# A change to a kernel

A Trainium2 kernel in Tile for eight cores. Each change is traced through the code before it is run; then its result is given, and at the end why.

## The inputs

From the reference program:

~~~python
kernel_name = 'mk_audio_tower_d1_tok_audfeat512_r4_2c1d9d'
~~~

The reference program's inputs, by name, type and shape, before any split over the cores:

~~~text
x: bfloat16 [8, 32, 750]
L0_tok_W_ve: bfloat16 [128, 32]
L0_tok_b_ve: bfloat16 [128]
L0_tok_W_lin: bfloat16 [128, 128]
L0_tok_b_lin: bfloat16 [128]
L0_attn_gamma: bfloat16 [128]
L0_attn_w_qkv: bfloat16 [128, 1536]
L0_attn_temperature: bfloat16 [8, 1, 1]
L0_attn_w_out: bfloat16 [512, 128]
L0_ffn_Wr: bfloat16 [128, 8]
L0_ffn_br: bfloat16 [8]
L0_ffn_W1: bfloat16 [8, 128, 512]
L0_ffn_b1: bfloat16 [8, 512]
L0_ffn_W2: bfloat16 [8, 512, 128]
L0_ffn_b2: bfloat16 [8, 128]
~~~

## The kernel

This version passes the check below.

~~~python
import math
import concourse.bass as bass
import concourse.tile as tile
from concourse import mybir
from concourse.libnrt import (
    PhysicalAddress,
    get_dma_mask_from_physical,
    logical_to_physical_core_id,
)
BF = mybir.dt.bfloat16
F32 = mybir.dt.float32
ACT = mybir.ActivationFunctionType
OP = mybir.AluOpType
AX = mybir.AxisListType
T = 750
J = 6
PV = 125
D = 128
E = 8
def input_shard_spec():
    return {"x": (("core_a", "core_b", "hbm"), None, None)}
def root_route(arm):
    node = arm.node_id_4
    base = arm.logical - arm.logical % 8
    root = logical_to_physical_core_id(base, node, trn_type="TRN2")
    mine = arm.pa.phys
    mask = get_dma_mask_from_physical(mine, root)
    pa = PhysicalAddress.from_phys(root, node_id=node)
    total = 0
    for r in range(8):
        ph = logical_to_physical_core_id(base + r, node, trn_type="TRN2")
        total += bin(get_dma_mask_from_physical(ph, root)).count("1")
    return pa, mask, total
def kernel(tc: tile.TileContext, ins: dict, outs: list) -> None:
    nc = tc.nc
    x = ins["x"]
    w_ve, b_ve = ins["L0_tok_W_ve"], ins["L0_tok_b_ve"]
    w_lin, b_lin = ins["L0_tok_W_lin"], ins["L0_tok_b_lin"]
    gamma, w_qkv = ins["L0_attn_gamma"], ins["L0_attn_w_qkv"]
    temp, w_out = ins["L0_attn_temperature"], ins["L0_attn_w_out"]
    w_r, b_r = ins["L0_ffn_Wr"], ins["L0_ffn_br"]
    w1, b1, w2, b2 = ins["L0_ffn_W1"], ins["L0_ffn_b1"], ins["L0_ffn_W2"], ins["L0_ffn_b2"]
    out = outs[0][:, :, :]
    b_ve, b_lin, gamma, b_r = b_ve[:], b_lin[:], gamma[:], b_r[:]
    temp, w_r, w1, b1, w2, b2, w_out = temp[:, :, :], w_r[:, :], w1[:, :, :], b1[:, :], w2[:, :, :], b2[:, :], w_out[:, :]
    with (
        tc.sbuf_pool(name="sb", bufs=1) as sb,
        tc.sbuf_pool(name="wk", bufs=8) as wk,
        tc.tile_pool(name="dr", bufs=1, space=bass.MemoryType.DRAM) as dr,
        tc.psum_pool(name="pacc", bufs=1) as pacc,
        tc.psum_pool(name="pl", bufs=2) as pl,
        tc.psum_pool(name="pu", bufs=4) as pu,
        tc.manual_schedule(engines={mybir.EngineType.PE, mybir.EngineType.Activation, mybir.EngineType.DVE,
                                    mybir.EngineType.Pool, mybir.EngineType.SP}),
    ):
        def unit(dt=F32):
            return pu.tile([128, 512 if dt == F32 else 1024], dt, name="u", tag="u")
        def lunit():
            return pl.tile([128, 512], F32, name="l", tag="l")
        nc.scalar.preload_act_table_set("natural_log_exp_and_others")
        xx = sb.tile([128, T], BF, name="xx")
        S = sb.tile([128, T], BF, name="S")
        wlin = sb.tile([128, 128], BF, name="wlin")
        wve = sb.tile([128, 4, 32], BF, name="wve")
        bcol = sb.tile([128, 2], BF, name="bcol")
        wqkv = sb.tile([128, 1536], BF, name="wqkv")
        gam = sb.tile([128, 1], BF, name="gam")
        tmp = sb.tile([128, 4], BF, name="tmp")
        wout = sb.tile([128, 4, 130], BF, name="wout")
        wr = sb.tile([128, 8], BF, name="wr")
        brb = sb.tile([128, 8], BF, name="brb")
        w1t = sb.tile([128, E, 512], BF, name="w1t")
        w1b = sb.tile([128, E, 512], BF, name="w1b")
        w2t = sb.tile([128, E, 4, 128], BF, name="w2t")
        b2t = sb.tile([24, 3, 128], BF, name="b2t")
        nc.sync.dma_start(out=xx[64:96, :], in_=x[0, :, :])
        nc.sync.dma_start(out=xx[96:128, :], in_=x[0, :, :])
        nc.sync.dma_start(out=wlin[:], in_=w_lin[:, :])
        nc.sync.dma_start(out=wve[:], in_=w_ve[:, :].unsqueeze(1).broadcast_to([128, 4, 32]))
        nc.sync.dma_start(out=S[0:32, :], in_=x[0, :, :])
        nc.sync.dma_start(out=S[32:64, 1:T], in_=x[0, :, 0:T - 1])
        nc.sync.dma_start(out=wout[:, :, 0:128], in_=w_out.rearrange("(p r) n -> r p n", r=128))
        nc.sync.dma_start(out=wqkv[:], in_=w_qkv[:, :])
        tv = temp.rearrange("(p r) a b -> r (a b p)", r=2)
        nc.sync.dma_start(out=tmp[0:64, :], in_=tv[0:1, :].broadcast_to([64, 4]))
        nc.sync.dma_start(out=tmp[64:128, :], in_=tv[1:2, :].broadcast_to([64, 4]))
        w1v = w1.rearrange("e d f -> d e f")
        w2v = w2.rearrange("e (p c) d -> p e c d", c=4)
        for q in (slice(0, 4), slice(4, 8)):
            nc.sync.dma_start(out=w1t[0:127, q, :], in_=w1v[0:127, q])
            nc.sync.dma_start(out=w1b[0:127, q, :], in_=w1v[127:128, q].broadcast_to([127, 4, 512]))
            if q.start == 0:
                nc.sync.dma_start(out=w1t[127:128, :, :], in_=b1.unsqueeze(0))
                nc.sync.dma_start(out=wr[:], in_=w_r)
                nc.sync.dma_start(out=brb[:], in_=b_r.unsqueeze(0).broadcast_to([128, 8]))
            nc.sync.dma_start(out=w2t[:, q, :, :], in_=w2v[:, q])
        ones = sb.tile([128, 128], BF, name="ones")
        nc.vector.memset(ones[:], 1.0)
        idc = sb.tile([128, 256], BF, name="idc")
        ident = idc[:, 0:128]
        nc.gpsimd.affine_select(out=ident, in_=ones[:], pattern=[[-1, 128]], compare_op=OP.is_equal,
                                fill=0.0, base=0, channel_multiplier=1)
        c9 = sb.tile([128, 1], F32, name="c9")
        nc.vector.memset(c9[:], 0.9)
        scol = sb.tile([128, 1], F32, name="scol")
        for i, v in enumerate((0.05, -0.05, -0.005, 0.005)):
            nc.vector.memset(scol[32 * i:32 * i + 32, :], v)
        lnb = sb.tile([128, 3], F32, name="lnb")
        nc.vector.memset(lnb[:, 0:1], 10.0 * math.log(2.0))
        nc.vector.memset(lnb[:, 1:2], 20.0 * math.log(2.0))
        nc.vector.memset(lnb[:, 2:3], 1e-5)
        nc.vector.tensor_scalar(idc[:, 128:256], ident, -1.0 / 128, None, OP.add)
        nc.gpsimd.dma_start(out=bcol[:, 0:1], in_=b_ve.unsqueeze(1))
        nc.gpsimd.dma_start(out=bcol[:, 1:2], in_=b_lin.unsqueeze(1))
        nc.gpsimd.dma_start(out=gam[:], in_=gamma.unsqueeze(1))
        orow = sb.tile([1, 384], BF, name="orow")
        nc.gpsimd.memset(orow[:], 1.0)
        nc.gpsimd.memset(b2t[:], 0.0)
        for i in range(3):
            nc.sync.dma_start(out=b2t[i::3, i, :], in_=b2)
        cwp = sb.tile([128, 2, E, 3], BF, name="cwp")
        xhT = sb.tile([128, 2, 375], BF, name="xhT")
        nc.gpsimd.memset(xhT[96:128], 1.0)
        osb = sb.tile([128, J, 128], BF, name="osb")
        nc.gpsimd.memset(osb[96:128], 0.0)
        gamf = sb.tile([128, 1], F32, name="gamf")
        nc.gpsimd.tensor_copy(gamf[:], gam[:])
        land = sb.tile([128, 8, 2, 384], BF, name="land")
        nc.gpsimd.memset(land[:], 0.0)
        for e in range(E):
            nc.gpsimd.tensor_sub(w1t[0:127, e, :], w1t[0:127, e, :], w1b[0:127, e, :])
        accA = pacc.tile([128, 512], F32, name="accA")
        accB = pacc.tile([128, 512], F32, name="accB")
        def warm(n):
            for _ in range(n):
                nc.tensor.matmul(accB[:, 384:512], lhsT=ones[:], rhs=ones[:], start=not wst, stop=True,
                                 skip_group_check=True)
                wst.append(1)
        wst = []
        warm(24)
        z0 = sb.tile([128, 1], F32, name="z0")
        nc.scalar.mul(z0[96:128, :], xx[96:128, T - 2:T - 1], -100.0)
        zz = sb.tile([128, 1], F32, name="zz")
        nc.scalar.activation(zz[96:128, :], xx[96:128, T - 1:T], ACT.Identity, scale=110.0, bias=z0[96:128, :])
        pt = unit()
        nc.tensor.matmul(pt[:, 0:256], lhsT=wlin[:], rhs=idc[:], start=True, stop=True)
        wlT = sb.tile([128, 256], BF, name="wlT")
        nc.scalar.copy(wlT[:], pt[:, 0:256])
        warm(5)
        pb = unit()
        nc.tensor.matmul(pb[0:1, 0:256], lhsT=bcol[:, 0:1], rhs=wlT[:], start=True, stop=False)
        nc.tensor.matmul(pb[0:1, 0:256], lhsT=bcol[:, 1:2], rhs=idc[:], start=False, stop=True)
        pw = unit()
        nc.tensor.matmul(pw[:, 0:256], lhsT=wve[:].rearrange("a b c -> a (b c)"), rhs=wlT[:], start=True, stop=True)
        brow = sb.tile([1, 2, 128], BF, name="brow")
        nc.scalar.copy(brow[:].rearrange("a k n -> a (k n)"), pb[0:1, 0:256])
        wc = sb.tile([128, 256], BF, name="wc")
        nc.scalar.mul(wc[:], pw[:, 0:256], scol[:])
        def bias3(i):
            return brow[:, i].unsqueeze(1).broadcast_to([1, 3, 128])
        y0 = sb.tile([128, 1], F32, name="y0")
        nc.vector.tensor_scalar(y0[64:96, :], xx[64:96, 0:1], 10.0, None, OP.mult)
        nc.vector.tensor_scalar(S[64:96, 0:1], xx[64:96, 0:1], 10.0, None, OP.mult)
        nc.vector.tensor_tensor_scan(S[64:96, 1:T], c9[64:96, :].broadcast_to([32, T - 1]), xx[64:96, 0:T - 1],
                                     y0[64:96, :], OP.mult, OP.add)
        nc.scalar.copy(S[32:64, 0:1], S[0:32, 0:1])
        H = T // 2
        nc.vector.tensor_tensor_scan(S[96:128, H:T][:, ::-1], c9[96:128, :].broadcast_to([32, H]),
                                     xx[96:128, H:T][:, ::-1], zz[96:128, :], OP.mult, OP.add)
        nc.vector.tensor_tensor_scan(S[96:128, 0:H][:, ::-1], c9[96:128, :].broadcast_to([32, H]),
                                     xx[96:128, 0:H][:, ::-1], S[96:128, H:H + 1], OP.mult, OP.add)
        Sv = S[:].rearrange("k (g p j) -> k g j p", g=2, j=3)
        junk = sb.tile([128, 128], BF, name="junk")
        wvT = sb.tile([128, 4, 128], BF, name="wvT")
        def at(t_, j):
            return t_[j // 3][:, (j % 3) * 128:(j % 3 + 1) * 128]
        def av(g, j):
            if g == 0 or j == 1:
                return accA[0:PV, (j if g == 0 else 3) * 128:(j if g == 0 else 3) * 128 + 128]
            return accB[0:PV, (j // 2) * 128:(j // 2) * 128 + 128]
        hc = [lunit(), lunit()]
        ss = sb.tile([128, J], F32, name="ss")
        vm = sb.tile([128, J], F32, name="vm")
        vl = sb.tile([128, J], F32, name="vl")
        r1 = sb.tile([128, J], F32, name="r1")
        xn = sb.tile([128, J, 128], BF, name="xn")
        st = sb.tile([128, 4, 6], F32, name="st")
        mv = sb.tile([128, 4, 2], F32, name="mv")
        cps = unit()
        k = 1e-24 / 128
        warm(6)
        def hmm(tile_of, col, g, last):
            for jj in range(3):
                nc.tensor.matmul(tile_of(g, jj), lhsT=Sv[:, g, jj, :],
                                 rhs=wc[:, col:col + 128], start=False, stop=last and jj == 2, skip_group_check=True)
        def rms(g):
            js = slice(3 * g, 3 * g + 3)
            nc.scalar.activation(vl[0:PV, js], vm[0:PV, js], ACT.Ln, scale=float(2.0 ** 40))
            nc.scalar.activation(r1[0:PV, js], vl[0:PV, js], ACT.Exp, scale=-0.5, bias=lnb[0:PV, 1:2])
        def norm(g):
            js = slice(3 * g, 3 * g + 3)
            nc.vector.tensor_tensor(xn[0:PV, js, :], hc[g][0:PV, 0:384].rearrange("a (b c) -> a b c", b=3),
                                    r1[0:PV, js].unsqueeze(2).broadcast_to([PV, 3, 128]), OP.mult)
        def second_moment(g):
            for j in range(3 * g, 3 * g + 3):
                nc.tensor.matmul(cps[:, 0:128], lhsT=xn[0:PV, j, :], rhs=xn[0:PV, j, :], start=j == 3, stop=j == 2)
        def xn_transpose(g):
            for j in range(3 * g, 3 * g + 3):
                nc.tensor.transpose(xps[:, j * 128:j * 128 + PV], xn[0:PV, j, :], idc[0:PV, 0:PV])
        xnT = sb.tile([128, 2, 3, PV], BF, name="xnT")
        xps = unit(BF)
        for g in (1, 0):
            nc.tensor.matmul(hc[g][0:PV, 0:384], lhsT=orow[:, 0:PV], rhs=bias3(1), start=True, stop=False,
                             skip_group_check=True)
            hmm(lambda g, j: hc[g][0:PV, j * 128:j * 128 + 128], 128, g, True)
        pv = unit(BF)
        for p in range(4):
            nc.tensor.transpose(pv[:, p * 128:(p + 1) * 128], wqkv[:, 1024 + p * 128:1024 + (p + 1) * 128], ident)
        for t_, n in ((accB, 2), (accA, 4)):
            nc.tensor.matmul(t_[0:PV, 0:128 * n], lhsT=orow[:, 0:PV],
                             rhs=brow[:, 0].unsqueeze(1).broadcast_to([1, n, 128]), start=True, stop=False,
                             skip_group_check=True)
        hmm(av, 0, 1, False)
        for jj in range(3):
            nc.scalar.activation(junk[0:PV], hc[1][0:PV, jj * 128:jj * 128 + 128], ACT.Square,
                                 accum_out=ss[0:PV, jj:jj + 1])
        nc.vector.bn_stats(st[0:PV, 0, :], hc[0][0:PV, 0:128])
        nc.vector.bn_stats(st[0:PV, 1, :], hc[0][0:PV, 128:256])
        nc.vector.tensor_scalar(vm[0:PV, 3:6], ss[0:PV, 0:3], 1.0 / 128, 1e-5 * k, OP.mult, OP.max)
        rms(1)
        for jj in range(2, 3):
            nc.vector.bn_stats(st[0:PV, jj, :], hc[0][0:PV, jj * 128:jj * 128 + 128])
        for jj in range(3):
            nc.vector.bn_aggr(mv[0:PV, jj, :], st[0:PV, jj, :])
        nc.vector.tensor_scalar(vm[0:PV, 0:3], mv[0:PV, 0:3, 1], 1e-5 * k, None, OP.max)
        rms(0)
        nc.scalar.copy(wvT[:].rearrange("a b c -> a (b c)"), pv[:, 0:512])
        norm(1)
        norm(0)
        warm(16)
        second_moment(1)
        xn_transpose(1)
        warm(3)
        second_moment(0)
        xn_transpose(0)
        warm(3)
        cmat = sb.tile([128, 128], BF, name="cmat")
        nc.vector.tensor_scalar(cmat[:], cps[:, 0:128], gamf[:], None, OP.mult)
        ck = [unit(), unit()]
        for i in range(2):
            nc.tensor.matmul(ck[i][:, 0:256], lhsT=cmat[:], rhs=wqkv[:, 512 + 256 * i:768 + 256 * i], start=True,
                             stop=True)
        cq = unit()
        nc.tensor.matmul(cq[:], lhsT=cmat[:], rhs=wqkv[:, 0:512], start=True, stop=True)
        cwk = sb.tile([128, 512], BF, name="cwk")
        cwq = sb.tile([128, 512], BF, name="cwq")
        pk = [sb.tile([128, 256], BF, name=f"pk{i}") for i in range(2)]
        prod = sb.tile([128, 512], BF, name="prod")
        nc.scalar.mul(cwk[:, 0:256], ck[0][:, 0:256], gamf[:])
        nc.vector.tensor_scalar(cwk[:, 256:512], ck[1][:, 0:256], gamf[:], None, OP.mult)
        nc.scalar.mul(cwq[:], cq[:], gamf[:])
        for i in range(2):
            q = slice(256 * i, 256 * i + 256)
            nc.vector.tensor_tensor(pk[i][:], wqkv[:, 512 + 256 * i:768 + 256 * i],
                                    cwk[:, q], OP.mult)
        wsum = sb.tile([128, 4], F32, name="wsum")
        for p in range(4):
            nc.scalar.activation(junk[:], wout[:, p, 0:128], ACT.Identity, scale=1.0 / 128, accum_out=wsum[:, p:p + 1])
        nc.scalar.copy(wout[:, :, 128], wsum[:])
        expt = sb.tile([128, 4], F32, name="expt")
        nc.scalar.activation(expt[:], tmp[:], ACT.Exp)
        gp = unit()
        warm(4)
        for h in range(8):
            p, r = h // 2, h % 2
            nc.tensor.matmul(gp[r * 64:(r + 1) * 64, p * 64:(p + 1) * 64], lhsT=wqkv[:, h * 64:(h + 1) * 64],
                             rhs=cwk[:, h * 64:(h + 1) * 64], start=p == 0, stop=False, skip_group_check=True)
        nr = unit()
        kv = [t_[:].rearrange("q (p r e) -> q r p e", r=2, e=64) for t_ in pk]
        for s_ in range(2):
            for r in range(2):
                nc.tensor.matmul(nr[r * 64:(r + 1) * 64, s_ * 128:s_ * 128 + 128], lhsT=ones[:, 0:64],
                                 rhs=kv[s_][:, r], start=s_ == 0, stop=s_ == 1, skip_group_check=True)
        warm(8)
        hmm(av, 0, 0, False)
        nm = sb.tile([128, 260], F32, name="nm")
        nl = sb.tile([128, 260], F32, name="nl")
        rn = sb.tile([128, 260], F32, name="rn")
        t1 = sb.tile([128, 4, 64], F32, name="t1")
        qs = sb.tile([128, 4], F32, name="qs")
        mx = sb.tile([128, 4], F32, name="mx")
        ea = sb.tile([128, 4, 64], F32, name="ea")
        sm = sb.tile([128, 4], F32, name="sm")
        rs = sb.tile([128, 4], F32, name="rs")
        en = sb.tile([128, 4, 64], BF, name="en")
        hv = [slice(0, 128), slice(128, 256)]
        pp = [slice(0, 2), slice(2, 4)]
        qv = slice(256, 260)
        for s_ in range(2):
            nc.vector.tensor_scalar(nm[:, hv[s_]], nr[:, hv[s_]], 1e-24, None, OP.max)
        nc.vector.tensor_tensor(prod[:, 0:512], wqkv[:, 0:512], cwq[:], OP.mult)
        for p in range(4):
            nc.tensor.matmul(gp[:, 256 + p:257 + p], lhsT=prod[:, p * 128:(p + 1) * 128], rhs=ones[:, 0:1],
                             start=False, stop=p == 3, skip_group_check=True)
        nc.vector.tensor_scalar(nm[:, qv], gp[:, qv], 1e-24, None, OP.max)
        for v_ in hv:
            nc.scalar.activation(nl[:, v_], nm[:, v_], ACT.Ln, scale=float(2.0 ** 20))
        for v_ in hv:
            nc.scalar.activation(rn[:, v_], nl[:, v_], ACT.Exp, scale=-0.5, bias=lnb[:, 0:1])
        nc.scalar.activation(nl[:, qv], nm[:, qv], ACT.Ln, scale=float(2.0 ** 20))
        nc.scalar.activation(rn[:, qv], nl[:, qv], ACT.Exp, scale=-0.5, bias=lnb[:, 0:1])
        nc.scalar.copy(xnT[:].rearrange("a g j p -> a (g j) p"),
                       xps[:, 0:768].rearrange("a (b c) -> a b c", b=J)[:, :, 0:PV])
        hT = [lunit(), lunit()]
        hT2 = unit()
        for t_, g in ((hT[0], 0), (hT2, 0), (hT[1], 1)):
            nc.tensor.matmul(t_[:, 0:375], lhsT=brow[:, 1], rhs=orow[:, 0:375], start=True, stop=False,
                             skip_group_check=True)
            nc.tensor.matmul(t_[:, 0:375], lhsT=wc[:, 128:256], rhs=Sv[:, g], start=False, stop=False,
                             skip_group_check=True)
        for s_ in range(2):
            c = slice(128 * s_, 128 * s_ + 128)
            nc.vector.tensor_tensor(t1[:, pp[s_]].rearrange("a b c -> a (b c)"), gp[:, c], rn[:, c], OP.mult)
        for s_ in range(2):
            nc.vector.tensor_reduce(mx[:, pp[s_]], t1[:, pp[s_]], AX.X, OP.max)
        nc.vector.scalar_tensor_tensor(qs[:], rn[:, 256:260], 8.0, expt[:], OP.mult, OP.mult)
        for p in (0, 1):
            nc.vector.tensor_scalar(t1[:, p], t1[:, p], mx[:, p:p + 1], qs[:, p:p + 1], OP.subtract, OP.mult)
        nc.vector.tensor_tensor(t1[:, 2:4], t1[:, 2:4], mx[:, 2:4].unsqueeze(2).broadcast_to([128, 2, 64]),
                                OP.subtract)
        nc.scalar.activation(ea[:, 0:2], t1[:, 0:2], ACT.Exp)
        for p in (2, 3):
            nc.scalar.activation(ea[:, p], t1[:, p], ACT.Exp, scale=qs[:, p:p + 1])
        for s_ in range(2):
            nc.vector.tensor_reduce(sm[:, pp[s_]], ea[:, pp[s_]], AX.X, OP.add)
            nc.vector.reciprocal(rs[:, pp[s_]], sm[:, pp[s_]])
            nc.vector.tensor_tensor(en[:, pp[s_]], ea[:, pp[s_]],
                                    rs[:, pp[s_]].unsqueeze(2).broadcast_to([128, 2, 64]), OP.mult)
        warm(32)
        u_ps = [unit(), unit()]
        um = sb.tile([128, 4, 130], BF, name="um")
        for s_ in range(2):
            if s_ == 1:
                warm(3)
            for p in (2 * s_, 2 * s_ + 1):
                for r in range(2):
                    q = slice(r * 64, (r + 1) * 64)
                    nc.tensor.matmul(u_ps[s_][q, (p % 2) * 130:(p % 2) * 130 + 129], lhsT=en[q, p, :],
                                     rhs=wout[q, p, 0:129], start=p % 2 == 0, stop=p % 2 == 1, skip_group_check=True)
            uv = u_ps[s_][:, 0:260].rearrange("a (b c) -> a b c", b=2)[:, :, 0:129]
            if s_ == 0:
                nc.scalar.copy(um[:, pp[s_], 0:129], uv)
            else:
                nc.vector.tensor_copy(um[:, pp[s_], 0:129], uv)
        warm(3)
        m_ps = unit()
        for p in range(4):
            nc.tensor.matmul(m_ps[:, 0:129], lhsT=wvT[:, p, :], rhs=um[:, p, 0:129], start=p == 0, stop=p == 3)
        mc = sb.tile([128, 128], BF, name="mc")
        mm = sb.tile([128, 128], BF, name="mm")
        nc.vector.tensor_scalar(mc[:], m_ps[:, 0:128], m_ps[:, 128:129], gamf[:], OP.subtract, OP.mult)
        nc.scalar.mul(mm[:], m_ps[:, 0:128], gamf[:])
        x2T = sb.tile([128, 2, 375], BF, name="x2T")
        sq = sb.tile([128, 2, 375], BF, name="sq")
        l2v = sb.tile([128, J], F32, name="l2v")
        r2 = sb.tile([128, J], F32, name="r2")
        r2b = sb.tile([128, J], BF, name="r2b")
        m8 = sb.tile([128, J, 8], F32, name="m8")
        ls = sb.tile([128, J, 8], F32, name="ls")
        es = sb.tile([128, J], F32, name="es")
        er = sb.tile([128, J], F32, name="er")
        lg = sb.tile([128, J, 8], F32, name="lg")
        ex = sb.tile([128, J, 8], F32, name="ex")
        e2 = sb.tile([128, J, 8], F32, name="e2")
        mk = sb.tile([128, J, 8], F32, name="mk")
        cwT = sb.tile([24, 2, PV], BF, name="cwT")
        cwd = dr.tile([2, 24, PV], BF, name="cwd")
        PEB = 5
        cwB = sb.tile([128, 2, E, 375], BF, name="cwB")
        P = slice(0, PV)
        warm(6)
        JS = [slice(0, 3), slice(3, 6)]
        held = {}
        def bc(t_, g):
            return t_[P, JS[g]].unsqueeze(2).broadcast_to([PV, 3, 8])
        def g_h(g):
            for t_ in (hT[g], hT2)[0:2 - g]:
                nc.tensor.matmul(t_[:, 0:375], lhsT=mc[:], rhs=xnT[:, g], start=False, stop=True,
                                 skip_group_check=True)
            if g == 0:
                nc.vector.tensor_copy(x2T[:, g], hT[g][:, 0:375])
                nc.scalar.activation(sq[:, g], hT2[:, 0:375], ACT.Square)
            else:
                nc.scalar.copy(x2T[:, g], hT[g][:, 0:375])
                nc.vector.tensor_tensor(sq[:, g], x2T[:, g], x2T[:, g], OP.mult)
        def g_stats(g):
            js = JS[g]
            lp = held["lp"] = unit()
            for jj in range(3):
                nc.tensor.matmul(lp[P, jj * 16:jj * 16 + 8], lhsT=x2T[:, g, jj * PV:jj * PV + PV], rhs=wr[:],
                                 start=jj == 0, stop=False, skip_group_check=True)
            for jj in range(3):
                nc.tensor.matmul(lp[P, jj * 16 + 8:jj * 16 + 9], lhsT=sq[:, g, jj * PV:jj * PV + PV],
                                 rhs=ones[:, 0:1], start=False, stop=jj == 2, skip_group_check=True)
        def g_ln(g):
            lv = held["lp"][:, 0:48].rearrange("a (b c) -> a b c", b=3)
            nc.scalar.activation(l2v[P, JS[g]], lv[P, :, 8], ACT.Ln, scale=1.0 / 128, bias=lnb[P, 2:3])
        def g_rs(g):
            js = JS[g]
            nc.scalar.activation(r2[P, js], l2v[P, js], ACT.Exp, scale=-0.5)
            nc.scalar.activation(r2b[P, js], l2v[P, js], ACT.Exp, scale=-0.5)
        def g_route(g):
            js = JS[g]
            lv = held["lp"][:, 0:48].rearrange("a (b c) -> a b c", b=3)
            nc.vector.tensor_tensor(lg[P, js], lv[P, :, 0:8], bc(r2, g), OP.mult)
            nc.vector.tensor_tensor(lg[P, js], lg[P, js], brb[P, :].unsqueeze(1).broadcast_to([PV, 3, 8]), OP.add)
            for j in range(3 * g, 3 * g + 3):
                nc.vector.max(m8[P, j], lg[P, j])
            nc.vector.tensor_tensor(ls[P, js], lg[P, js], m8[P, js, 0:1].broadcast_to([PV, 3, 8]), OP.subtract)
            nc.vector.tensor_tensor(mk[P, js], lg[P, js], m8[P, js, 1:2].broadcast_to([PV, 3, 8]), OP.is_ge)
        def g_ex(g):
            nc.scalar.activation(ex[P, JS[g]], ls[P, JS[g]], ACT.Exp)
        def g_r2(g):
            pr = held["pr"] = unit()
            for jj in range(3):
                nc.tensor.matmul(pr[:, jj * PV:jj * PV + PV],
                                 lhsT=r2b[P, 3 * g + jj:3 * g + jj + 1].broadcast_to([PV, 128]), rhs=idc[P, P],
                                 start=jj == 0, stop=jj == 2, skip_group_check=True)
        def g_cw(g):
            js = JS[g]
            nc.vector.tensor_reduce(es[P, js], ex[P, js], AX.X, OP.add)
            nc.vector.tensor_tensor(e2[P, js], ex[P, js], mk[P, js], OP.mult)
            nc.vector.reciprocal(er[P, js], es[P, js])
            nc.vector.tensor_tensor(cwp[P, g].rearrange("a b c -> a c b"), e2[P, js], bc(er, g), OP.mult)
        def g_xh(g):
            nc.vector.tensor_tensor(xhT[0:127, g], x2T[0:127, g], held["pr"][0:127, 0:375], OP.mult)
        def g_cwT(g):
            ps = unit(BF)
            nc.tensor.transpose(ps[0:24, 0:PV], cwp[P, g].rearrange("a b c -> a (b c)"), idc[P, P])
            held["ct"] = ps
        def g_cwd(g):
            nc.scalar.copy(cwT[:, g, :], held["ct"][0:24, 0:PV])
            nc.sync.dma_start(out=cwd[g], in_=cwT[:, g, :])
            e0 = PEB if g == 0 else 0
            nc.sync.dma_start(out=cwB[:, g, e0:].rearrange("a b c -> a (b c)"),
                              in_=cwd[g:g + 1, 3 * e0:24].rearrange("a b c -> a (b c)").broadcast_to(
                                  [128, (E - e0) * 375]))
        def g_acc(g):
            for jj in range(3):
                nc.tensor.matmul(av(g, jj), lhsT=xnT[:, g, jj], rhs=mm[:], start=False,
                                 stop=False, skip_group_check=True)
        def g_b2(g):
            for jj in range(3):
                nc.tensor.matmul(av(g, jj), lhsT=cwT[:, g, :], rhs=b2t[:, jj], start=False, stop=False,
                                 skip_group_check=True)
        xe = sb.tile([128, E, 2, 375], BF, name="xe")
        cnt = [0]
        def scaled(e, g, j0, n, pe=False):
            c = slice(j0 * PV, (j0 + n) * PV)
            if pe:
                ps = lunit() if e % 2 else unit()
                for i in range(n):
                    nc.tensor.matmul(ps[:, i * PV:(i + 1) * PV],
                                     lhsT=cwp[P, g, e, j0 + i:j0 + i + 1].broadcast_to([PV, 128]), rhs=idc[P, P],
                                     start=i == 0, stop=i == n - 1, skip_group_check=True)
                nc.vector.tensor_tensor(xe[:, e, g, c], xhT[:, g, c], ps[:, 0:n * PV], OP.mult)
            else:
                nc.vector.tensor_tensor(xe[:, e, g, c], xhT[:, g, c], cwB[:, g, e, c], OP.mult)
        def expert(e, g, j0, n, side, nxt):
            nt = n * PV
            per = 4 // n
            for c0 in range(0, 4, per):
                u = lunit() if cnt[0] % 3 == 2 else unit()
                for i in range(per):
                    nc.tensor.matmul(u[:, i * nt:(i + 1) * nt], lhsT=w1t[:, e, c0 + i::4],
                                     rhs=xe[:, e, g, j0 * PV:(j0 + n) * PV], start=i == 0,
                                     stop=i == per - 1, skip_group_check=True)
                for c, a in nxt:
                    if c == c0:
                        scaled(*a)
                hb = wk.tile([128, 512], BF, name="hb")
                if cnt[0] not in (3, 11, 14) if cnt[0] < 16 else cnt[0] % 8 in (0, 1, 3, 4, 6):
                    nc.scalar.activation(hb[:, 0:per * nt], u[:, 0:per * nt], ACT.Relu)
                else:
                    nc.vector.tensor_scalar(hb[:, 0:per * nt], u[:, 0:per * nt], 0.0, None, OP.max)
                cnt[0] += 1
                pend.append((e, g, j0, n, c0, per, nt, hb))
                if len(pend) > 3:
                    second(*pend.pop(0))
                for f, *a in side.pop(cnt[0], ()):
                    f(*a)
        pend = []
        def second(e, g, j0, n, c0, per, nt, hb):
            for i in range(per):
                for jj in range(n):
                    nc.tensor.matmul(av(g, j0 + jj),
                                     lhsT=hb[:, i * nt + jj * PV:i * nt + (jj + 1) * PV], rhs=w2t[:, e, c0 + i, :],
                                     start=False, stop=e == E - 1 and c0 + i == 3, skip_group_check=True)
        ov = out.rearrange("r (g p j) n -> g p r j n", g=2, j=3)
        lv4 = land[:].rearrange("p r g (j n) -> p r g j n", j=3)
        with tc.collective(replica_groups=[list(range(8))], shared_outs=[land[:]], sems=4) as cc:
            def ship(i, g, jl, n):
                j0 = 3 * g + jl
                nc.scalar.copy(osb[P, j0:j0 + n].rearrange("a b c -> a (b c)"),
                               accA[P, 0:384] if n == 3 else av(g, jl))
                for arm in tc.SwitchCoreId([mybir.EngineType.Pool], n=256):
                    pa, mask, total = root_route(arm)
                    dst = land[:, :, g, jl * 128:(jl + n) * 128]
                    cc.remote_dma(dst[:, arm.logical % 8], osb[:, j0:j0 + n].rearrange("a b c -> a (b c)"),
                                  remote_sem=cc.sems[i], pid=pa.pnc, routing_id=pa.rid, dma_engine_mask=mask)
                    if arm.logical % 8 == 0:
                        cc.wait_inc(cc.sems[i], total, acquire=[dst])
                nc.sync.dma_start(out=ov[g][:, :, jl:jl + n, :], in_=lv4[0:PV, :, g, jl:jl + n, :])
            g_h(0)
            g_h(1)
            warm(8)
            g_stats(0)
            g_ln(0)
            g_rs(0)
            g_acc(0)
            g_acc(1)
            warm(1)
            g_r2(0)
            g_route(0)
            g_ex(0)
            warm(18)
            g_cw(0)
            g_xh(0)
            scaled(0, 0, 0, 3, pe=True)
            g_cwT(0)
            g_cwd(0)
            scaled(1, 0, 0, 3, pe=True)
            warm(4)
            side = {2: [(g_stats, 1)], 3: [(g_ln, 1)], 4: [(g_rs, 1)], 7: [(g_route, 1)],
                    9: [(g_ex, 1)], 10: [(g_cw, 1)], 12: [(g_cwT, 1)], 13: [(g_cwd, 1)], 16: [(g_b2, 0)],
                    18: [(g_r2, 1)], 20: [(g_xh, 1)], 24: [(g_b2, 1)]}
            pieces = [(0, 0, 3), (1, 0, 1), (1, 1, 1), (1, 2, 1)]
            order = [(e, i) for i in range(len(pieces)) for e in range(E)]
            def look(e, i):
                return (e,) + pieces[i] + (i == 0 and e < PEB,)
            for k_, (e, i) in enumerate(order):
                nxt = []
                if i == 0 and e + 2 < PEB:
                    nxt = [(1, order[k_ + 2])]
                elif i == 0 and PEB <= e + 1 < E:
                    nxt = [(1, order[k_ + 1])]
                elif i == 0 and e == E - 1:
                    nxt = [(3, order[k_ + a]) for a in (1, 2, 3)]
                elif i > 0 and k_ + 3 < len(order):
                    nxt = [(0, order[k_ + 3])]
                expert(e, *pieces[i], side, [(c, look(*o)) for c, o in nxt])
                if e == E - 1:
                    side[cnt[0] + 4] = [(ship, i) + pieces[i]]
            while pend:
                second(*pend.pop(0))
            ship(3, 1, 2, 1)
~~~

## The check

Each version is built for the chip and then run in the instruction-level simulator with its race detector on. The run must end, and the outputs must be finite and agree with the reference within bounds. A version can fail by a data race, a semaphore race, a deadlock, NaN or inf, wrong values, a read of memory that it has not written, or a refusal by the build. The simulator fills memory that was never written with NaN and refuses most reads of bytes that still belong to an earlier tile. Tile gives a tile its slot at its first write; tiles of one tag take their slots in the order in which the code first writes them, while other ready work may be reordered; a deadlock over slots is found when the kernel is built. The race detector takes semaphore waits and drains, with what follows from them, as order. Queue order serves between TensorE's matmuls and transposes, except in the row-tile case below; on another engine it does not order a compute instruction's write after an earlier compute instruction's read, whatever the distance. It also counts as data races, when nothing orders them, two engines on one PSUM bank and 32-partition quadrant, reads included; two matmuls from different row tiles of one tiling mode into one bank and quadrant; and two Pool instructions in which different Q7 cores both read or both write the same 16 partitions, the cores being counted from each operand's start partition. A wait on an engine's compute instruction covers its earlier compute instructions. Most reads of SBUF or PSUM bytes last written under another tensor's name are refused, padding included.

## Change 1, to the kernel above

~~~diff
--- before.py
+++ after.py
@@ -58,8 +58,9 @@
         def lunit():
             return pl.tile([128, 512], F32, name="l", tag="l")
         nc.scalar.preload_act_table_set("natural_log_exp_and_others")
-        xx = sb.tile([128, T], BF, name="xx")
-        S = sb.tile([128, T], BF, name="S")
+        XG = sb.tile([128, 376], BF, name="XG")
+        SC = sb.tile([128, 375], BF, name="SC")
+        PR = sb.tile([128, 375], BF, name="PR")
         wlin = sb.tile([128, 128], BF, name="wlin")
         wve = sb.tile([128, 4, 32], BF, name="wve")
         bcol = sb.tile([128, 2], BF, name="bcol")
@@ -73,14 +74,13 @@
         w1b = sb.tile([128, E, 512], BF, name="w1b")
         w2t = sb.tile([128, E, 4, 128], BF, name="w2t")
         b2t = sb.tile([24, 3, 128], BF, name="b2t")
-        nc.sync.dma_start(out=xx[64:96, :], in_=x[0, :, :])
-        nc.sync.dma_start(out=xx[96:128, :], in_=x[0, :, :])
+        xg = x[0, :, :].rearrange("c (g k) -> g c k", g=2)
+        nc.sync.dma_start(out=XG[0:64, 1:376], in_=xg)
         nc.sync.dma_start(out=wlin[:], in_=w_lin[:, :])
         nc.sync.dma_start(out=wve[:], in_=w_ve[:, :].unsqueeze(1).broadcast_to([128, 4, 32]))
-        nc.sync.dma_start(out=S[0:32, :], in_=x[0, :, :])
-        nc.sync.dma_start(out=S[32:64, 1:T], in_=x[0, :, 0:T - 1])
+        nc.sync.dma_start(out=XG[64:128, 0:375], in_=xg)
+        nc.sync.dma_start(out=wqkv[:], in_=w_qkv[:, :])
         nc.sync.dma_start(out=wout[:, :, 0:128], in_=w_out.rearrange("(p r) n -> r p n", r=128))
-        nc.sync.dma_start(out=wqkv[:], in_=w_qkv[:, :])
         tv = temp.rearrange("(p r) a b -> r (a b p)", r=2)
         nc.sync.dma_start(out=tmp[0:64, :], in_=tv[0:1, :].broadcast_to([64, 4]))
         nc.sync.dma_start(out=tmp[64:128, :], in_=tv[1:2, :].broadcast_to([64, 4]))
@@ -102,14 +102,26 @@
                                 fill=0.0, base=0, channel_multiplier=1)
         c9 = sb.tile([128, 1], F32, name="c9")
         nc.vector.memset(c9[:], 0.9)
-        scol = sb.tile([128, 1], F32, name="scol")
-        for i, v in enumerate((0.05, -0.05, -0.005, 0.005)):
-            nc.vector.memset(scol[32 * i:32 * i + 32, :], v)
+        zc = sb.tile([128, 1], F32, name="zc")
+        nc.vector.memset(zc[:], 0.0)
+        P9 = sb.tile([128, 375], BF, name="P9")
+        scol = sb.tile([128, 4], F32, name="scol")
+        nc.vector.memset(scol[:], 0.0)
+        for i, (lo, hi) in enumerate(((-0.05, 0.05 + 0.005 / 0.9), (-0.005 / 0.9, 0.005))):
+            nc.vector.memset(scol[32:64, i:i + 1], lo)
+            nc.vector.memset(scol[96:128, i:i + 1], hi)
+            nc.vector.memset(scol[0:32, 3 - i:4 - i], lo)
+            nc.vector.memset(scol[64:96, 3 - i:4 - i], hi)
+        nc.vector.tensor_tensor_scan(P9[:], c9[:].broadcast_to([128, 375]), zc[:].broadcast_to([128, 375]), 1.0,
+                                     OP.mult, OP.add)
+        init = sb.tile([128, 1], F32, name="init")
+        nc.gpsimd.memset(init[:], 0.0)
         lnb = sb.tile([128, 3], F32, name="lnb")
         nc.vector.memset(lnb[:, 0:1], 10.0 * math.log(2.0))
         nc.vector.memset(lnb[:, 1:2], 20.0 * math.log(2.0))
         nc.vector.memset(lnb[:, 2:3], 1e-5)
         nc.vector.tensor_scalar(idc[:, 128:256], ident, -1.0 / 128, None, OP.add)
+        nc.gpsimd.dma_start(out=XG[32:64, 0:1], in_=x[0, :, 374:375])
         nc.gpsimd.dma_start(out=bcol[:, 0:1], in_=b_ve.unsqueeze(1))
         nc.gpsimd.dma_start(out=bcol[:, 1:2], in_=b_lin.unsqueeze(1))
         nc.gpsimd.dma_start(out=gam[:], in_=gamma.unsqueeze(1))
@@ -139,9 +151,6 @@
         wst = []
         warm(24)
         z0 = sb.tile([128, 1], F32, name="z0")
-        nc.scalar.mul(z0[96:128, :], xx[96:128, T - 2:T - 1], -100.0)
-        zz = sb.tile([128, 1], F32, name="zz")
-        nc.scalar.activation(zz[96:128, :], xx[96:128, T - 1:T], ACT.Identity, scale=110.0, bias=z0[96:128, :])
         pt = unit()
         nc.tensor.matmul(pt[:, 0:256], lhsT=wlin[:], rhs=idc[:], start=True, stop=True)
         wlT = sb.tile([128, 256], BF, name="wlT")
@@ -152,24 +161,26 @@
         nc.tensor.matmul(pb[0:1, 0:256], lhsT=bcol[:, 1:2], rhs=idc[:], start=False, stop=True)
         pw = unit()
         nc.tensor.matmul(pw[:, 0:256], lhsT=wve[:].rearrange("a b c -> a (b c)"), rhs=wlT[:], start=True, stop=True)
+        wF = sb.tile([128, 4, 256], BF, name="wF")
+        wX, wS = [wF[:, 3], wF[:, 0]], [wF[:, 2], wF[:, 1]]
+        nc.scalar.copy(XG[0:32, 0:1], XG[0:32, 1:2])
+        nc.scalar.mul(wF[:, 0, 128:256], pw[:, 128:256], scol[:, 0:1])
+        nc.scalar.mul(z0[96:128, :], XG[96:128, 373:374], -100.0)
+        nc.scalar.activation(init[96:128, :], XG[96:128, 374:375], ACT.Identity, scale=110.0, bias=z0[96:128, :])
+        for i in (1, 2, 3):
+            nc.scalar.mul(wF[:, i, 128:256], pw[:, 128:256], scol[:, i:i + 1])
         brow = sb.tile([1, 2, 128], BF, name="brow")
-        nc.scalar.copy(brow[:].rearrange("a k n -> a (k n)"), pb[0:1, 0:256])
-        wc = sb.tile([128, 256], BF, name="wc")
-        nc.scalar.mul(wc[:], pw[:, 0:256], scol[:])
         def bias3(i):
             return brow[:, i].unsqueeze(1).broadcast_to([1, 3, 128])
-        y0 = sb.tile([128, 1], F32, name="y0")
-        nc.vector.tensor_scalar(y0[64:96, :], xx[64:96, 0:1], 10.0, None, OP.mult)
-        nc.vector.tensor_scalar(S[64:96, 0:1], xx[64:96, 0:1], 10.0, None, OP.mult)
-        nc.vector.tensor_tensor_scan(S[64:96, 1:T], c9[64:96, :].broadcast_to([32, T - 1]), xx[64:96, 0:T - 1],
-                                     y0[64:96, :], OP.mult, OP.add)
-        nc.scalar.copy(S[32:64, 0:1], S[0:32, 0:1])
-        H = T // 2
-        nc.vector.tensor_tensor_scan(S[96:128, H:T][:, ::-1], c9[96:128, :].broadcast_to([32, H]),
-                                     xx[96:128, H:T][:, ::-1], zz[96:128, :], OP.mult, OP.add)
-        nc.vector.tensor_tensor_scan(S[96:128, 0:H][:, ::-1], c9[96:128, :].broadcast_to([32, H]),
-                                     xx[96:128, 0:H][:, ::-1], S[96:128, H:H + 1], OP.mult, OP.add)
-        Sv = S[:].rearrange("k (g p j) -> k g j p", g=2, j=3)
+        nc.vector.tensor_scalar(init[0:32, :], XG[0:32, 1:2], 10.0, None, OP.mult)
+        nc.vector.tensor_tensor_scan(SC[0:64, :], c9[0:64, :].broadcast_to([64, 375]), XG[0:64, 1:376], init[0:64, :],
+                                     OP.mult, OP.add)
+        nc.vector.tensor_tensor(PR[0:32, :], P9[0:32, :], SC[0:32, 374:375].broadcast_to([32, 375]), OP.mult)
+        nc.vector.tensor_tensor_scan(SC[64:128, ::-1], c9[64:128, :].broadcast_to([64, 375]), XG[64:128, 0:375][:, ::-1],
+                                     init[64:128, :], OP.mult, OP.add)
+        nc.vector.tensor_copy(brow[:].rearrange("a k n -> a (k n)"), pb[0:1, 0:256])
+        nc.vector.tensor_tensor(PR[96:128, :], P9[96:128, ::-1], SC[96:128, 0:1].broadcast_to([32, 375]), OP.mult)
+        fv = [t_.rearrange("k (p j) -> k j p", j=3) for t_ in (XG[:, 0:375], SC[:], PR[:])]
         junk = sb.tile([128, 128], BF, name="junk")
         wvT = sb.tile([128, 4, 128], BF, name="wvT")
         def at(t_, j):
@@ -189,10 +200,15 @@
         cps = unit()
         k = 1e-24 / 128
         warm(6)
-        def hmm(tile_of, col, g, last):
-            for jj in range(3):
-                nc.tensor.matmul(tile_of(g, jj), lhsT=Sv[:, g, jj, :],
-                                 rhs=wc[:, col:col + 128], start=False, stop=last and jj == 2, skip_group_check=True)
+        def feats(g):
+            q = slice(0, 32) if g else slice(96, 128)
+            return [(0, slice(0, 128), wX[g]), (2, q, wS[1 - g]), (1, slice(0, 128), wS[g])]
+        def hmm(tile_of, col, g, which, first, last):
+            for f, q, w in [feats(g)[i] for i in which]:
+                for jj in range(3):
+                    nc.tensor.matmul(tile_of(g, jj), lhsT=fv[f][q, jj, :], rhs=w[q, col:col + 128],
+                                     start=first and f == 0 and jj == 0, stop=last and jj == 2,
+                                     skip_group_check=True)
         def rms(g):
             js = slice(3 * g, 3 * g + 3)
             nc.scalar.activation(vl[0:PV, js], vm[0:PV, js], ACT.Ln, scale=float(2.0 ** 40))
@@ -209,10 +225,15 @@
                 nc.tensor.transpose(xps[:, j * 128:j * 128 + PV], xn[0:PV, j, :], idc[0:PV, 0:PV])
         xnT = sb.tile([128, 2, 3, PV], BF, name="xnT")
         xps = unit(BF)
-        for g in (1, 0):
-            nc.tensor.matmul(hc[g][0:PV, 0:384], lhsT=orow[:, 0:PV], rhs=bias3(1), start=True, stop=False,
-                             skip_group_check=True)
-            hmm(lambda g, j: hc[g][0:PV, j * 128:j * 128 + 128], 128, g, True)
+        def hct(g, j):
+            return hc[g][0:PV, j * 128:j * 128 + 128]
+        hmm(hct, 128, 1, (0, 1), True, False)
+        hmm(hct, 128, 1, (2,), False, False)
+        nc.tensor.matmul(hc[1][0:PV, 0:384], lhsT=orow[:, 0:PV], rhs=bias3(1), start=False, stop=True,
+                         skip_group_check=True)
+        hmm(hct, 128, 0, (0, 2, 1), True, False)
+        nc.tensor.matmul(hc[0][0:PV, 0:384], lhsT=orow[:, 0:PV], rhs=bias3(1), start=False, stop=True,
+                         skip_group_check=True)
         pv = unit(BF)
         for p in range(4):
             nc.tensor.transpose(pv[:, p * 128:(p + 1) * 128], wqkv[:, 1024 + p * 128:1024 + (p + 1) * 128], ident)
@@ -220,7 +241,6 @@
             nc.tensor.matmul(t_[0:PV, 0:128 * n], lhsT=orow[:, 0:PV],
                              rhs=brow[:, 0].unsqueeze(1).broadcast_to([1, n, 128]), start=True, stop=False,
                              skip_group_check=True)
-        hmm(av, 0, 1, False)
         for jj in range(3):
             nc.scalar.activation(junk[0:PV], hc[1][0:PV, jj * 128:jj * 128 + 128], ACT.Square,
                                  accum_out=ss[0:PV, jj:jj + 1])
@@ -234,10 +254,14 @@
             nc.vector.bn_aggr(mv[0:PV, jj, :], st[0:PV, jj, :])
         nc.vector.tensor_scalar(vm[0:PV, 0:3], mv[0:PV, 0:3, 1], 1e-5 * k, None, OP.max)
         rms(0)
+        for i in (0, 1):
+            nc.scalar.mul(wF[:, i, 0:128], pw[:, 0:128], scol[:, i:i + 1])
         nc.scalar.copy(wvT[:].rearrange("a b c -> a (b c)"), pv[:, 0:512])
         norm(1)
         norm(0)
         warm(16)
+        for i in (2, 3):
+            nc.scalar.mul(wF[:, i, 0:128], pw[:, 0:128], scol[:, i:i + 1])
         second_moment(1)
         xn_transpose(1)
         warm(3)
@@ -282,7 +306,8 @@
                 nc.tensor.matmul(nr[r * 64:(r + 1) * 64, s_ * 128:s_ * 128 + 128], lhsT=ones[:, 0:64],
                                  rhs=kv[s_][:, r], start=s_ == 0, stop=s_ == 1, skip_group_check=True)
         warm(8)
-        hmm(av, 0, 0, False)
+        for g in (1, 0):
+            hmm(av, 0, g, (0, 1, 2), False, False)
         nm = sb.tile([128, 260], F32, name="nm")
         nl = sb.tile([128, 260], F32, name="nl")
         rn = sb.tile([128, 260], F32, name="rn")
@@ -316,8 +341,9 @@
         for t_, g in ((hT[0], 0), (hT2, 0), (hT[1], 1)):
             nc.tensor.matmul(t_[:, 0:375], lhsT=brow[:, 1], rhs=orow[:, 0:375], start=True, stop=False,
                              skip_group_check=True)
-            nc.tensor.matmul(t_[:, 0:375], lhsT=wc[:, 128:256], rhs=Sv[:, g], start=False, stop=False,
-                             skip_group_check=True)
+            for f, q, w in feats(g):
+                nc.tensor.matmul(t_[:, 0:375], lhsT=w[q, 128:256], rhs=fv[f][q], start=False, stop=False,
+                                 skip_group_check=True)
         for s_ in range(2):
             c = slice(128 * s_, 128 * s_ + 128)
             nc.vector.tensor_tensor(t1[:, pp[s_]].rearrange("a b c -> a (b c)"), gp[:, c], rn[:, c], OP.mult)
~~~

### Trace

1. Hunks in order.
 - `xx`, `S` become `XG` [128,376], `SC` [128,375], `PR` [128,375].
 - Two loads fill `XG` with the halves of x; the `wqkv` load moves ahead of `wout`.
 - `scol` grows to four columns; `zc`, `P9`, `init` are new; a Pool DMA fills `XG[32:64, 0:1]`.
 - `zz` goes; `init[96:128]` takes its role.
 - `wc` becomes `wF` [128,4,256]; the `brow` copy moves from ScalarE to VectorE; the scans run per half.
 - `hmm` takes `feats(g)`: two K=128 terms and one K=32 term.
 - The `hc` groups open with a feature matmul (start) and close with the bias.
 - `hmm(av,…)` for g=1 moves later; the low half of `wF` is written later from `pw`.
 - The `hT` groups take three feature terms each.

2. Layout of `XG`. `c (g k) -> g c k` gives 2×32×375. Rows 0:32 columns 1:376 hold x[0:375] and rows 32:64 hold x[375:750]. Rows 64:128 hold the same at columns 0:375. Read as `XG[:, 0:375]`, rows 0:64 are x[t-1] and rows 64:128 are x[t]. Column 0 of rows 0:32 is the ScalarE copy of x[0]; column 0 of rows 32:64 is x[374] from the Pool DMA. Column 375 of rows 64:128 is never written, and the reads stop at 374. The destination is [64,375] against a 3-D source of equal count and order; the printed lines do not show a rule about that.

3. Forward scan. Is the shifted recurrence equivalent? Old: S_0 = 10x0, S_t = 0.9S_{t-1} + x[t-1]. New: Y_0 = 0.9·10x0 + x0 = 10x0 and Y_t = 0.9Y_{t-1} + x[t], so S_t = Y_{t-1} = (Y_t − x_t)/0.9. The old weight −0.005 becomes −0.005/0.9 on Y and +0.005/0.9 on x_t, which are the `scol` constants. Half 1 starts from `init[32:64]` = 0 and needs 0.9^(k+1)·Y_374. `P9[k]` is 0.9^(k+1), since its scan starts at 1.0, and `PR[0:32]` multiplies by `SC[0:32, 374]`. Equal.

4. Backward scan. `init[96:128]` = 110·x[749] − 100·x[748], the old `zz`. Rows 64:96 start at 0; the carry is `P9[::-1]` times `SC[96:128, 0]`, giving 0.9 at k=374. Equal. The Pool memset of `init` covers all rows before the ScalarE and VectorE writes under Tile's dependencies. Scan inputs start in the same quadrant, as do the `P9` and `SC` inputs of each `PR` product.

5. Weights. Column 0 of `scol`: rows 32:64 −0.05, rows 96:128 0.05+0.005/0.9. Column 3 holds the same on rows 0:32 and 64:96. Columns 1 and 2 hold −0.005/0.9 and 0.005 likewise; the rest is 0. `wX[0]` = column 3 and `wS[0]` = column 2 select half 0; `wX[1]`, `wS[1]` select half 1. For g=1 `PR[0:32]` meets `wS[0][0:32]` = −0.005/0.9; for g=0 `PR[96:128]` meets `wS[1][96:128]` = 0.005. Values agree.

6. Unwritten reads. `PR` rows 32:96 are never written; `fv[f][q]` reads only 0:32 or 96:128. `wF[:, i, 128:256]` is written before `hc`, and `wF[:, i, 0:128]` before the moved `hmm(av…)`. All four i are covered.

7. Slots of tag "u" (4). First writes: `pt`, `pb`, `pw`, `pv`, then `cps`, `xps`, `ck`. `pw` now lives until the `wF` muls for i=2,3. `cps` and `xps` can take the banks of `pt` and `pb`, whose last reads are `wlT` and the `brow` copy. `ck[0]` needs a third release; the `pw` muls and the `wvT` copy wait only on earlier work. No cycle.

8. Accumulation bits. `start=first and f == 0 and jj == 0` clears the bank once; jj=1,2 overwrite clear columns; later terms and the bias add. Sound in queue order.

9. Does queue order hold in every group? The new K=32 terms create row tiles. For g=1 `q = slice(0, 32)` puts `PR` at row tile 0, and the bias `lhsT=orow[:, 0:PV]` (K=1, partition 0) is also row tile 0. Same tile, so order holds in `hc[1]`.

10. For g=0 `q = slice(96, 128)`. `hmm(hct, 128, 0, (0, 2, 1), True, False)` issues X jj=0..2 (K=128), SC jj=0..2 (K=128), then PR jj=0..2: K=32 at row 96, M=125, columns 0:128, 128:256, 256:384 of `hc[0]`. The next TensorE matmul is the bias into `hc[0][0:PV, 0:384]`: K=1 at row 0, M=125. Both fit a 32-row by 128-column tile, in row groups 96 and 0, and write the same bank, the same quadrants and the same columns.

11. Is anything between them? The bias reads `brow`, written by VectorE before `PR[96:128]`; the earlier `hc[1]` bias already needed that tick, and the PR matmul waits on a later VectorE tick. Either wait names VectorE, not completion of the PR matmuls. No other matmul stands between. The Trainium skill's PSUM page says different row tiles may not access one bank at the same time and that software must synchronise them. It measured two such writes raising the collision error, or giving silently wrong sums at small widths. Tile gives these two TensorE instructions queue order only, which does not serve across row tiles of one tiling mode in one bank and quadrant. The suspicion stands.

12. Other places. In `hT[0]` and `hT2` a K=1 bias at row 0 and PR at row 96 are separated by the K=128 X term. In `accA` the g=1, jj=1 PR (row 0) and the g=0 PR (row 96) have K=128 matmuls between. These are not adjacent, unlike the pair in `hc[0]`.

13. Weighing. Arithmetic, coverage and slots close. The adjacent row-96 and row-0 writes into `hc[0]` occur on every schedule, since the PE order is manual. The forecast is a data race in that PSUM bank; the remaining doubt is whether the K=1 bias is treated as a 32-row tile.

Verdict before the run: it fails with a data race (chance of passing: 23 in 100).

### Result

The version failed with a data race.

~~~text
concourse.bass_interp.WorkerRaceCondition: Worker process crashed during simulation: 1 (exit code 1), 2 (exit code 1), 3 (exit code 1), 4 (exit code 1), 5 (exit code 1), 6 (exit code 1), 7 (exit code 1), 8 (exit code 1)
Worker 1 raised bass_rust.PsumBankConflict: PSUM bank conflict (core 0): PE WRITE(l_259) and the earlier PE WRITE(l_259) both use PSUM bank 3, partitions 0-31, and nothing orders them: the earlier instruction is PE instruction #116 and engine PE is only synchronized with PE instructions through #66. PSUM collision: two Tensor Engine matmuls from different row tiles (stationary operands at SBUF partitions 96 and 0, tiling mode 32x128) write the same PSUM bank quadrant (partitions 0-124 and 0-124) without ordering. The PE array runs different row tiles of one tiling mode concurrently; on trn2 th [cut]
Prior Instruction I-295 :  PE Matmult out=[dt.float32@l_259_set+256:[[512, 125], [1, 128]]] in=[dt.bfloat16@wF_242_set+98688:[[1024, 32], [1, 128]], dt.bfloat16@PR_116_set+36002:[[375, 32], [3, 125]]] start_tensor_calc=False stop_tensor_calc=False tile_size=(32, 128) tile_position=(96, 0) ldweights=False  layer=timed_kernel
Current Instruction I-296 :  PE Matmult out=[dt.float32@l_259_set:[[512, 125], [1, 384]]] in=[dt.bfloat16@brow_250_set+128:[[256, 1], [0, 3], [1, 128]], dt.bfloat16@orow_178_set:[[384, 1], [1, 125]]] start_tensor_calc=False stop_tensor_calc=True tile_size=(32, 128) tile_position=(0, 0) ldweights=False  update:S[PE_88]+=10 layer=timed_kernel
Prior Instruction Traceback:
File "kernel.py", line 234, in kernel
hmm(hct, 128, 0, (0, 2, 1), True, False)
File "kernel.py", line 209, in hmm
nc.tensor.matmul(tile_of(g, jj), lhsT=fv[f][q, jj, :], rhs=w[q, col:col + 128],
~~~

## Trying a fix

Step 10 found it: `PR` (I-295, row 96) and the bias (I-296, row 0) write `l_259`, bank 3, unordered; the mode text is cut. The slice `q` must become one row tile everywhere, `hT` and `accA` included; zeroed `PR` rows 32:96 permit K=128.

~~~diff
--- before.py
+++ after.py
@@ -117,4 +117,5 @@
         init = sb.tile([128, 1], F32, name="init")
         nc.gpsimd.memset(init[:], 0.0)
+        nc.gpsimd.memset(PR[:], 0.0)
         lnb = sb.tile([128, 3], F32, name="lnb")
         nc.vector.memset(lnb[:, 0:1], 10.0 * math.log(2.0))
@@ -202,5 +203,5 @@
         warm(6)
         def feats(g):
-            q = slice(0, 32) if g else slice(96, 128)
+            q = slice(0, 128)
             return [(0, slice(0, 128), wX[g]), (2, q, wS[1 - g]), (1, slice(0, 128), wS[g])]
         def hmm(tile_of, col, g, which, first, last):
~~~

All feature terms become K=128, so no matmul at row 96 meets a bias at row 0. Extra rows add zero: `PR[32:96]` is cleared, and `scol` is zero where the other half's carry lies. The g=1 term now waits for both carries, which depend on no `hc` result. No tile is added. A fault in values or a later race hidden by the first remains possible, but the traced arithmetic makes passing likely. Chance of passing: 86 in 100.

The patched version passed the check.

The pass confirms that K=128 `PR` terms with zeroed rows satisfy the check; the patched version was not run on a chip. It cures the fault. "the mode text is cut" is wrong: the message prints the tiling mode as 32x128, and only the explanation after it is cut. "must become one row tile everywhere" is too strong: a wait for the earlier matmul or an explicit drain between such a pair would serve too; the message names only `hc[0]`, and no run tested `hT` or `accA` alone. The patch gives up the K=32 terms, and the g=1 `PR` matmuls in `hc[1]` now wait for `PR[96:128]`, a lost chance of overlap with the backward scan.

## Why change 1 failed

The deciding rule is in the message and in the Trainium skill's PSUM page: queue order does not separate different row tiles of one mode that write the same PSUM bank and quadrant, so software must.

Before the change the feature matmuls used all 128 rows of `Sv` and `wc`, so none of them started at row 96.

A chip would be harmed: the skill page measured error 1004 for such pairs at 4 or more fp32 columns, and these write 128 and 384.

The trace in hindsight. Steps 10 and 11 decided it, and both hold: no other matmul stands between the two writes.

The result settles step 13's doubt: the K=1 bias does run as a 32-row tile, `tile_size=(32, 128)`. The patched version's pass keeps the `XG` loads, so step 2's unequal-rank DMA builds, and it supports the arithmetic of steps 3 to 5. Step 12's pairs were not reached by the failing run; the patched version no longer has them, since its `PR` terms use all 128 rows, so neither run shows whether a K=128 matmul between two row tiles would have been enough.

To carry over. When a matmul is cut to a slice of the rows, compare its row tile with those of the other matmuls of the same tiling mode, K=1 bias terms included, that write the same PSUM bank and quadrant; queue order does not separate different row tiles of one mode.
